# A change to a kernel

A Trainium2 kernel in Tile for eight cores. Each change is traced through the code before it is run; then its result is given, and at the end why.

## The inputs

From the reference program:

~~~python
kernel_name = 'mk_prb_d1_jaxref_r8_040e68'
_drawn_inputs = setup_float32
def setup_float32(seed: int=0):
    np.random.seed(seed)
    _w = jnp.asarray
    def _L0_attn_setup():
        import jax, jax.numpy as jnp
        import numpy as np
        from jax import lax
        B, L, H = (2, 128, 256)
        E, N, TR, K = (512, 16, 128, 4)
        key = jax.random.key(0)
        ks = jax.random.split(key, 10)
        s = lambda d: 1.0 / np.sqrt(d)
        return {'input_states': jax.random.normal(ks[0], (B, L, H), jnp.float32), 'W_in': jax.random.normal(ks[1], (H, 2 * E), jnp.float32) * s(H), 'conv_kernel': jax.random.normal(ks[2], (E, 1, K), jnp.float32) * s(K), 'conv_bias': jax.random.normal(ks[3], (E,), jnp.float32) * 0.01, 'W_x': jax.random.normal(ks[4], (E, TR + 2 * N), jnp.float32) * s(E), 'W_dt': jax.random.normal(ks[5], (TR, E), jnp.float32) * s(TR), 'b_dt': jax.random.normal(ks[6], (E,), jnp.float32) * 0.01, 'W_out': jax.random.normal(ks[7], (E, H), jnp.float32) * s(E), 'A_log': jax.random.uniform(ks[8], (E, N), jnp.float32, 0.0, 2.0), 'D': jax.random.normal(ks[9], (E,), jnp.float32)}
    _L0_attn_in = _L0_attn_setup()
    def _L0_ffn_setup():
        import jax, jax.numpy as jnp
        import numpy as np
        B, S, H, E, K, I = (2, 128, 256, 32, 8, 96)
        key = jax.random.key(0)
        ks = jax.random.split(key, 5)
        scaled = lambda k, shp, fan: jax.random.normal(k, shp, jnp.float32) * fan ** (-0.5)
        return {'hidden_states': jax.random.normal(ks[0], (B, S, H), jnp.float32), 'router_w': scaled(ks[1], (E, H), H), 'w_gate': scaled(ks[2], (E, H, I), H), 'w_up': scaled(ks[3], (E, H, I), H), 'w_down': scaled(ks[4], (E, I, H), I)}
    _L0_ffn_in = _L0_ffn_setup()
    _d = {'L0_attn_input_states': _L0_attn_in['input_states'], 'L0_attn_W_in': _L0_attn_in['W_in'], 'L0_attn_conv_kernel': _L0_attn_in['conv_kernel'], 'L0_attn_conv_bias': _L0_attn_in['conv_bias'], 'L0_attn_W_x': _L0_attn_in['W_x'], 'L0_attn_W_dt': _L0_attn_in['W_dt'], 'L0_attn_b_dt': _L0_attn_in['b_dt'], 'L0_attn_W_out': _L0_attn_in['W_out'], 'L0_attn_A_log': _L0_attn_in['A_log'], 'L0_attn_D': _L0_attn_in['D'], 'L0_ffn_router_w': _L0_ffn_in['router_w'], 'L0_ffn_w_gate': _L0_ffn_in['w_gate'], 'L0_ffn_w_up': _L0_ffn_in['w_up'], 'L0_ffn_w_down': _L0_ffn_in['w_down']}
    _x0 = _d['L0_attn_input_states']
    _d['L0_attn_input_states'] = jax.random.normal(jax.random.fold_in(jax.random.key(0), 1), (16, 256, 256), dtype=_x0.dtype)
    del _x0
    return _d
def setup_float32(seed=0):
    import zlib
    import numpy as np
    out = dict(_drawn_inputs(seed))
    spreads = {}
    factors = {'L0_attn_conv_bias': 8.0, 'L0_attn_b_dt': 22.201}
    for name, (base, spread) in spreads.items():
        noise = np.random.default_rng([zlib.crc32(name.encode()), seed]).standard_normal(out[name].shape)
        drawn = base * np.exp(spread * noise) if base else spread * noise
        out[name] = jnp.asarray(drawn.astype(out[name].dtype))
    for name, factor in factors.items():
        out[name] = (out[name] * factor).astype(out[name].dtype)
    return out
def setup_inputs():
    return {k: jnp.asarray(v).astype(jnp.bfloat16) for k, v in setup_float32(0).items()}
~~~

## The kernel

This version passes the check below. Parts that the changes do not touch are left out, as marked.

~~~python
import concourse.bass as bass
from concourse import mybir
import concourse.tile as tile
from contextlib import ExitStack
from concourse.libnrt import PhysicalAddress, get_dma_mask_from_physical
from concourse.replica_groups import logical_to_physical_core_id
AF = mybir.ActivationFunctionType
ALU = mybir.AluOpType
ENG = mybir.EngineType
BF = mybir.dt.bfloat16
F32 = mybir.dt.float32
AX = mybir.AxisListType
def input_shard_spec():
    return {"L0_attn_input_states": (("core_a", "core_b", "hbm"), None, None)}
def kernel(tc, ins, outs):
# ... lines 16 to 23 left out
    b_dt = ins["L0_attn_b_dt"]
    w_out = ins["L0_attn_W_out"]
    a_log = ins["L0_attn_A_log"]
    d_in = ins["L0_attn_D"]
    rw = ins["L0_ffn_router_w"]
    wg = ins["L0_ffn_w_gate"]
# ... lines 30 to 40 stand in the diff
        tc.sbuf_pool(name="wrk", bufs=2) as wrk,
        tc.psum_pool(name="pbig", bufs=2) as pbig,
        tc.psum_pool(name="pyp", bufs=1) as pyp,
        tc.psum_pool(name="psml", bufs=3) as psml,
# ... lines 45 to 51 stand in the diff
        nc.scalar.dma_start(out=al[:], in_=a_log[:, :].rearrange("(k p) n -> p k n", p=128))
        win = cst.tile([128, 2, 1024], BF, name="win")
        winv = w_in[:, :].rearrange("(k p) e -> p k e", p=128)
        nc.sync.dma_start(out=win[:, :, 0:512], in_=winv[:, :, 0:512])
        wx = cst.tile([128, 4, 160], BF, name="wx")
        nc.sync.dma_start(out=wx[:], in_=w_x[:, :].rearrange("(k p) d -> p k d", p=128))
        wdt = cst.tile([128, 512], BF, name="wdt")
        nc.sync.dma_start(out=wdt[:], in_=w_dt[:, :])
        rw_sb = cst.tile([32, 256], BF, name="rw_sb")
        nc.sync.dma_start(out=rw_sb[:], in_=rw[:, :])
        nc.sync.dma_start(out=win[:, :, 512:1024], in_=winv[:, :, 512:1024])
        wgu_t = cst.tile([128, 4, 2, 2, 8, 96], BF, tag="wgu", name="wgu")
        def load_gu(q):
            es = slice(q * 8, q * 8 + 8)
# ... lines 66 to 69 left out
        load_gu(1)
        wds = cst.tile([128, NT, 256], BF, name="wds")
        wo = cst.tile([128, 4, 256], BF, name="wo")
        epst = cst.tile([128, 1], F32, name="epst")
        nc.vector.memset(epst[:], 1e-5)
        wrm = cst.tile([128, 512], BF, tag="dtT", name="wrm")
# ... lines 76 to 82 stand in the diff
        nc.gpsimd.affine_select(out=idb[:], in_=idb[:], pattern=[[-1, 128]], compare_op=ALU.is_equal,
# ... lines 84 to 113 stand in the diff
        xnb = cst.tile([128, 4, 256], BF, tag="xnb", name="xnb")
        xn = cst.tile([128, 4, 256], F32, tag="dB3", name="xn")
        for j in range(4):
            nc.vector.bn_stats(out=st[:, j, :], in_=x_sb[:, j, :])
# ... lines 118 to 146 stand in the diff
            if et in (3, 0):
                ph = pbig.tile([128, 512], F32, tag="b", name="ph")
            else:
                ph = psml.tile([128, 512], F32, tag="m", name="ph")
            for k in range(2):
                nc.tensor.matmul(ph[:], win[:, k, et * 128:et * 128 + 128], xT[:, k, :], start=(k == 0), stop=(k == 1))
            hv = hid[:, et, :, 3:259]
            pv = ph[:].rearrange("p (b l) -> p b l", b=2)
            if et != 3:
                nc.scalar.copy(out=hv, in_=pv)
            else:
                nc.vector.tensor_copy(out=hv, in_=pv)
        cacc = cst.tile([128, 512], F32, tag="xnb", name="cacc")
        cav = cacc[:].rearrange("p (b l) -> p b l", b=2)
        nc.vector.tensor_scalar(out=cav, in0=hid[:, 3, :, 0:256], scalar1=ckf[:, 0:1], scalar2=None, op0=ALU.mult)
# ... lines 162 to 169 stand in the diff
            else:
                pc = pbig.tile([128, 512], F32, tag="b", name="pc")
            pv = pc[:].rearrange("p (b l) -> p b l", b=2)
# ... lines 173 to 186 stand in the diff
                nc.tensor.matmul(pbo[:, j, :], hs[:, et, j * 128:(j + 1) * 128], wx[:, et, 128:144],
                                 start=(et == 0), stop=(et == 3))
        bo = cst.tile([128, 4, 16], F32, name="bo")
        nc.vector.tensor_copy(out=bo[:], in_=pbo[:])
        dts = cst.tile([128, 4, 512], F32, name="dts")
        u = cst.tile([128, 4, 512], BF, name="u")
        uT = cst.tile([128, 4, 4, 128], BF, name="uT")
        dD = cst.tile([128, 4, 128], BF, name="dD")
        xt32 = cst.tile([128, 2, 512], F32, tag="e4", name="xt32")
        lg = cst.tile([128, 4, 32], F32, name="lg")
        mx = cst.tile([128, 4, 8], F32, name="mx")
# ... lines 198 to 213 stand in the diff
            ps["u", et] = psml.tile([128, 4, 128], BF, tag="m", name="pu")
            for j in range(4):
                nc.tensor.transpose(ps["u", et][:, j, :], u[:, et, j * 128:(j + 1) * 128], idb[:])
        def u_ev(et, eng):
            pu = ps.pop(("u", et))
            if eng is nc.scalar:
                nc.scalar.copy(out=uT[:, et], in_=pu[:])
# ... lines 221 to 241 stand in the diff
        bcv = [cst.tile([128, 2048], BF, name=f"bcv{i}") for i in range(4)]
        for i in range(4):
            nc.sync.dma_start(out=bcv[i][:], in_=cdram[i * 2:i * 2 + 2].rearrange("c b n l -> (c b n l)").unsqueeze(0).broadcast_to([128, 2048]))
        dB = [cst.tile([128, 4, 4, 128], BF, tag=f"dB{i}", name=f"dB{i}") for i in range(3)]
        def build_dB(i):
            if i == 3:
                dB.append(cst.tile([128, 4, 4, 128], BF, tag="dB3", name="dB3"))
            nc.gpsimd.affine_select(out=dB[i][:], in_=bo[:, :, i * 4:i * 4 + 4].unsqueeze(3).broadcast_to([128, 4, 4, 128]),
# ... lines 250 to 261 stand in the diff
                for k in range(2):
                    nc.tensor.matmul(ps["l"][:, j, :], xt32[:, k, j * 128:(j + 1) * 128], rwT[:, k, :], start=(k == 0), stop=(k == 1))
        def router_l2():
            for j in range(4):
                nc.vector.max(out=mx[:, j, :], in_=ps["l"][:, j, :])
            nc.vector.tensor_tensor(out=ex[:], in0=ps["l"][:], in1=mx[:, :, 0:1].broadcast_to([128, 4, 32]), op=ALU.subtract)
            nc.vector.tensor_tensor(out=mk[:], in0=ps["l"][:], in1=mx[:, :, 7:8].broadcast_to([128, 4, 32]), op=ALU.is_ge)
        def router_a():
            nc.scalar.activation(out=ex[:], in_=ex[:], func=AF.Exp)
        def router_p():
            nc.vector.tensor_tensor(out=mk[:], in0=mk[:], in1=ex[:], op=ALU.mult)
            nc.vector.tensor_reduce(out=sm[:], in_=mk[:], axis=AX.X, op=ALU.add)
            nc.vector.reciprocal(out=sm[:], in_=sm[:])
            nc.vector.tensor_tensor(out=wtk[:], in0=mk[:], in1=sm[:].unsqueeze(2).broadcast_to([128, 4, 32]), op=ALU.mult)
        def router_o():
# ... lines 277 to 284 stand in the diff
        wbs = {}
        def load_wb(g2):
            wb = wrk.tile([128, 2, 3, 512], BF, tag="wb", bufs=2, name="wb")
            for q, c, p0, p1 in ((0, 0, 0, 96), (1, 0, 96, 128), (1, 1, 0, 64), (2, 1, 64, 128), (2, 2, 0, 32), (3, 2, 32, 128)):
                nc.sync.dma_start(out=wb[p0:p1, :, c, :], in_=wrv[q, g2 * 2:g2 * 2 + 2, :].unsqueeze(0).broadcast_to([p1 - p0, 2, 512]))
            wbs[g2] = wb
        def gate_mm(et):
            ps["g", et] = psml.tile([128, 512], F32, tag="m", name="pg")
            for k in range(2):
                nc.tensor.matmul(ps["g", et][:], win[:, k, 512 + et * 128:512 + et * 128 + 128], xT[:, k, :], start=(k == 0), stop=(k == 1))
        def gate_act(et):
            nc.scalar.activation(out=sg[:, et, :], in_=ps.pop(("g", et))[:], func=AF.Silu)
        hms = [cst.tile([128, 512], BF, name=f"hm{t}") for t in range(NT)]
        sts = {}
        def moe_mm(t, i):
            q, tt = divmod(t, 6)
            wf = wgu_t[:, q].rearrange("p g k e i -> p g k (e i)")
            gu = psml.tile([128, 512], F32, tag="m", name="gu")
            for k in range(2):
                nc.tensor.matmul(gu[:], wf[:, i, k, tt * 128:(tt + 1) * 128], xT[:, k, :], start=(k == 0), stop=(k == 1))
            ps["m", t, i] = gu
        def moe_u(t):
            nc.scalar.copy(out=hms[t][:], in_=ps.pop(("m", t, 1))[:])
# ... lines 308 to 315 left out
        yg = [cst.tile([128, 512], BF, name=f"yg{i}") for i in range(4)]
        pys = {}
        bus = {}
        hsts = {}
        zs = {}
        def exps(i):
            et, c = divmod(i, 8)
            dv = dts[:, et, :].rearrange("p (b l) -> p b l", b=2)
            if et < 3:
                for n in range(2):
                    nn = c * 2 + n
                    nc.scalar.activation(out=abuf[i % NABUF][:, :, n, 1:256], in_=dv[:, :, 1:256], func=AF.Exp, scale=negA[:, et, nn:nn + 1])
            else:
                av = abuf[i % NABUF][:].rearrange("p b n l -> p (b n) l")
                for n in range(4):
                    nn = (c % 4) * 4 + n
                    nc.scalar.activation(out=av[:, n, 1:256], in_=dv[:, c // 4, 1:256], func=AF.Exp, scale=negA[:, et, nn:nn + 1])
        def pe_bu(i):
            et, c = divmod(i, 8)
            bu = pbig.tile([128, 2, 2, 256], F32, tag="b", name="bu")
            if et < 3:
                d = dB[c // 2]
                n0 = (c % 2) * 2
                for j in range(4):
                    nc.tensor.matmul(bu[:, j // 2, :, (j % 2) * 128:(j % 2) * 128 + 128], uT[:, et, j, :], d[:, j, n0:n0 + 2, :], start=(j % 2 == 0), stop=(j % 2 == 1))
            else:
                d = dB[c % 4]
                for np_ in range(2):
                    for h in range(2):
                        j = (c // 4) * 2 + h
                        nc.tensor.matmul(bu[:, np_, :, h * 128:h * 128 + 128], uT[:, et, j, :], d[:, j, np_ * 2:np_ * 2 + 2, :], start=(h == 0), stop=(h == 1))
            bus[i] = bu
        def scan(i):
            a = abuf[i % NABUF]
            hst = wrk.tile([128, 1024], BF, tag="hst", bufs=8, name="hst")
# ... lines 351 to 360 stand in the diff
                eng.tensor_tensor(out=z[:].rearrange("p (c f) -> p c f", c=2), in0=z[:].rearrange("p (c f) -> p c f", c=2), in1=cv, op=ALU.mult)
            zs[i] = z
        def pe_y(i):
            et, c = divmod(i, 8)
            if c == 0:
                pys[et] = pyp.tile([128, 512], F32, tag="y", name="py")
# ... lines 367 to 373 stand in the diff
            else:
                b0 = (c // 4) * 256
                if c % 4 == 0:
                    nc.tensor.matmul(pys[et][:, b0:b0 + 256], dD[:, et, :], hs[:, et, b0:b0 + 256], start=True, stop=False)
                for n in range(4):
                    nc.tensor.matmul(pys[et][:, b0:b0 + 256], idb[:], z[:, n * 256:n * 256 + 256], start=False, stop=(c % 4 == 3 and n == 3))
        def gating(et, lo=0, hi=512):
            nc.vector.tensor_tensor(out=yg[et][:, lo:hi], in0=pys[et][:, lo:hi], in1=sg[:, et, lo:hi], op=ALU.mult)
        pos = {}
        def out_begin(jp):
            pos[jp] = psml.tile([128, 512], F32, tag="m", name="po")
            nc.tensor.matmul(pos[jp][:], idb[:], x_sb[:, jp * 2:jp * 2 + 2, :].rearrange("p j h -> p (j h)"), start=True, stop=False)
        def out_moe(jp, t):
            for jj in range(2):
                j = jp * 2 + jj
                nc.tensor.matmul(pos[jp][:, jj * 256:jj * 256 + 256], hms[t][:, j * 128:(j + 1) * 128], wds[:, t, :], start=False, stop=False)
        def out_ssm(jp, et):
            for jj in range(2):
                j = jp * 2 + jj
                nc.tensor.matmul(pos[jp][:, jj * 256:jj * 256 + 256], yg[et][:, j * 128:(j + 1) * 128], wo[:, et, :],
# ... lines 394 to 415 left out
        PE_, ACT_, DVE_, POOL_, SP_ = "PE", "ACT", "DVE", "POOL", "SP"
        handle = {PE_: nc.tensor, ACT_: nc.scalar, DVE_: nc.vector, POOL_: nc.gpsimd, SP_: nc.sync}
        ops = {}
        def op(name, engs, deps, fn, prio, alloc=None, table=None, at=0.0):
            ops[name] = dict(name=name, engs=engs, deps=list(deps), fn=fn, prio=prio, alloc=alloc, table=table, at=at, readers=[])
        def reads(tile_op, reader):
            ops[tile_op]["readers"].append(reader)
        def load_rest():
# ... lines 424 to 430 stand in the diff
        for i in range(4):
            op(("dB", i), {POOL_: 1.94}, [], lambda e, i=i: build_dB(i), (0, 3, 8, 12)[i])
# ... lines 433 to 439 stand in the diff
        for et in range(4):
# ... lines 441 to 456 stand in the diff
            op(("wb", g), {SP_: 4.0}, ["rs"] + ([("w", t) for t in range(g * 6 - 12, g * 6 - 6)] if g >= 2 else []),
               lambda e, g=g: load_wb(g), 10 * g)
        op("rest", {SP_: 3.0}, [("wb", 1)], lambda e: load_rest(), 15)
# ... lines 460 to 466 stand in the diff
            op(("ga", t), {ACT_: 0.48}, [("gmm2", t)], lambda e, t=t: moe_g(t), 1100 + t, table="silu", alloc="sgt")
            reads(("gmm2", t), ("ga", t))
            op(("h", t), {DVE_: 0.335}, [("ga", t), ("uc", t)], lambda e, t=t: moe_h(t), 300 + t)
            reads(("ga", t), ("h", t))
# ... lines 471 to 480 stand in the diff
            reads(("S", i), ("y", i))
            op(("y", i), {PE_: 0.55}, [("z", i)] + ([("y", i - 1)] if i else []) + ([("yg", et - 1)] if c == 0 and et else []) + ["dD"],
               lambda e, i=i: pe_y(i), -50 + i)
        for et in range(3):
            op(("yg", et), {DVE_: 0.61}, [("y", et * 8 + 7), ("gact", et)], lambda e, et=et: gating(et), -150)
        for b in range(2):
            op(("yg", 3 + b), {DVE_: 0.34}, [("y", 27 + 4 * b), ("gact", 3)], lambda e, b=b: gating(3, b * 256, b * 256 + 256), -150)
            op(("ob", b), {PE_: 0.25}, [("ga", NT - 1)] if b else [("ga", OB0)], lambda e, b=b: out_begin(b), 1190 + b * 10, alloc="m")
            for t in range(NT):
                op(("po", b, t), {PE_: 0.27}, [("ob", b), ("w", t), "rest"], lambda e, b=b, t=t: out_moe(b, t), 1200 + b * 100 + t)
            for et in range(3):
                op(("os", b, et), {PE_: 0.27}, [("ob", b), ("yg", et), "rest"], lambda e, b=b, et=et: out_ssm(b, et), 1200 + b * 100 + 50 + et)
            op(("os", b, 3), {PE_: 0.27}, [("yg", 3 + b)] + [("po", b, t) for t in range(NT)] + [("os", b, et) for et in range(3)],
               lambda e, b=b: out_ssm(b, 3), -150)
            op(("mine", b), {ACT_: 0.49}, [("os", b, 3)],
               lambda e, b=b: nc.scalar.copy(out=mine[:, b * 512:b * 512 + 512], in_=pos[b][:]), -200, table="any")
            reads(("ob", b), ("mine", b))
            op(("send", b), {POOL_: 0.1}, [("mine", b), "open"], lambda e, b=b: send(b), -200)
        op("open", {POOL_: 0.1}, wgu_free, lambda e: open_gather(), -200)
        live = {"m": [], "b": [], "hst": [], "sgt": []}
        caps = {"m": 3, "b": 2, "hst": 8, "sgt": 6}
# ... lines 502 to 514 stand in the diff
                if d not in done:
                    return None
                t = max(t, done[d] + (0.0 if on[d] == eng else LAT))
            if o["alloc"]:
                held = []
                for owner in live[o["alloc"]]:
                    ends = [done.get(x) for x in ops[owner]["readers"]]
                    held.append(None if None in ends else max(ends) + LAT)
                if len(held) >= caps[o["alloc"]]:
                    if sum(h is None for h in held) >= caps[o["alloc"]]:
                        return None
                    known = sorted(h for h in held if h is not None)
                    t = max(t, known[len(held) - caps[o["alloc"]]] if len(known) > len(held) - caps[o["alloc"]] else 1e9)
            return t
        def place(o, eng, start, dur):
            nonlocal table
            o["fn"](handle[eng])
            left.discard(o["name"])
            done[o["name"]] = start + dur
            on[o["name"]] = eng
            free[eng] = start + dur
            if o["alloc"]:
                held = live[o["alloc"]]
                for owner in list(held):
                    ends = [done.get(x) for x in ops[owner]["readers"]]
                    if None not in ends and max(ends) <= start:
                        held.remove(owner)
                held.append(o["name"])
        def silu_ready():
            if batch >= len(BATCH):
                return False
            n_e = sum(("E", i) in done for i in range(32))
            n_s = sum(("S", i) in done and done[("S", i)] <= now for i in range(32))
# ... lines 548 to 553 stand in the diff
                    continue
                cands = []
                n_e = sum(("E", i) in done for i in range(32))
                n_s = sum(("S", i) in done and done[("S", i)] <= now + 1e-9 for i in range(32))
                in_batch = batch < len(BATCH) and table == "silu"
                hi = bounds[batch] if batch < len(BATCH) else NT
                for name in left:
                    o = ops[name]
                    if eng not in o["engs"]:
                        continue
                    if isinstance(name, tuple) and name[0] in ("gmm2", "gmm") and not in_batch:
                        if not (batch < len(BATCH) and silu_ready()):
# ... lines 566 to 570 left out
                    if eng == ACT_ and o["table"] == "exp" and in_batch:
                        continue
                    if eng == ACT_ and o["table"] == "silu" and not in_batch and not silu_ready():
                        continue
                    at = ready_at(o, eng)
                    if at is None or at > now + 1e-9:
                        continue
                    prio = o["prio"]
                    if eng == PE_ and in_batch and isinstance(name, tuple) and name[0] in ("gmm", "gmm2"):
                        prio = -60 if sum(("S", x) in done and ("y", x) not in done for x in range(32)) < 6 else 1100
                    if eng == ACT_ and isinstance(name, tuple):
                        if name[0] == "E":
                            prio = name[1] + (0 if name[1] - n_s < AHEAD else 2000)
                    if eng == DVE_ and POOL_ in o["engs"]:
                        waiting = sum(1 for x in left if POOL_ in ops[x]["engs"] and DVE_ in ops[x]["engs"]
                                      and (ready_at(ops[x], POOL_) or 1e9) <= now)
                        if free[POOL_] < now + 0.8 and waiting < 2:
                            continue
                        if waiting >= 4:
                            prio = -120
                    cands.append((prio, str(name), o))
                if not cands:
# ... lines 593 to 599 stand in the diff
            if batch < len(BATCH) and table == "silu" and all(("ga", t) in done for t in range(bounds[batch])) and all(("gact", e) in done for g in gates_in[:batch + 1] for e in g):
                batch += 1
                table = "silu0"
                continue
            nxt = [f for f in free.values() if f > now + 1e-9] + [d + LAT for d in done.values() if d + LAT > now + 1e-9] + [d for d in done.values() if d > now + 1e-9] + [o["at"] for o in (ops[x] for x in left) if o["at"] > now + 1e-9]
            now = min(nxt) if nxt else now + 1.0
            assert now < 400, sorted(map(str, left))
        coll.close()
~~~

## The check

Each version is built for the chip and then run in the instruction-level simulator with its race detector on. The run must end, and the outputs must be finite and agree with the reference within bounds. A version can fail by a data race, a semaphore race, a deadlock, NaN or inf, wrong values, a read of memory that it has not written, or a refusal by the build. The simulator fills memory that was never written with NaN and refuses most reads of bytes that still belong to an earlier tile. Tile gives a tile its slot at its first write; tiles of one tag take their slots in the order in which the code first writes them, while other ready work may be reordered; a deadlock over slots is found when the kernel is built.

## Change 1, to the kernel above

~~~diff
--- before.py
+++ after.py
@@ -30,11 +30,12 @@
     wu = ins["L0_ffn_w_up"]
     wd = ins["L0_ffn_w_down"]
     NT = 24
-    BATCH = [8, 16]
-    LEAD = [4, 4]
+    BATCH = [10, 14]
+    LEAD = [3, 3]
     AHEAD = 4
-    OB0 = 16
-    BCV = 24.5
+    OB0 = 18
+    BCV = 22.5
+    SPE = 0
     NABUF = 10
     with (
         tc.sbuf_pool(name="cst", bufs=1) as cst,
@@ -45,7 +46,9 @@
         tc.manual_schedule(engines={ENG.Activation, ENG.SP, ENG.PE, ENG.DVE, ENG.Pool}),
     ):
         x_sb = cst.tile([128, 4, 256], BF, name="x_sb")
-        nc.sync.dma_start(out=x_sb[:], in_=x[:, :, :].rearrange("b (s p) h -> p (b s) h", p=128))
+        xv = x[:, :, :].rearrange("b (s p) h -> p (b s) h", p=128)
+        nc.sync.dma_start(out=x_sb[:, 0:2], in_=xv[:, 0:2])
+        nc.scalar.dma_start(out=x_sb[:, 2:4], in_=xv[:, 2:4])
         ck = cst.tile([128, 4, 4], BF, name="ck")
         nc.gpsimd.dma_start(out=ck[:], in_=conv_k[:, :, :].rearrange("(k p) o t -> p k (o t)", p=128))
         al = cst.tile([128, 4, 16], BF, name="al")
@@ -76,7 +79,7 @@
         nc.vector.memset(wrm[:], 0.0)
         for i in range(2):
             pwm = psml.tile([128, 512], F32, tag="m", name="pwm")
-            for _ in range(8):
+            for _ in range(6):
                 nc.tensor.matmul(pwm[:], wrm[:, 0:128], wrm[:], start=True, stop=True)
         idb = cst.tile([128, 128], BF, name="idb")
         nc.gpsimd.memset(idb[:], 1.0)
@@ -84,30 +87,15 @@
                                 fill=0.0, base=0, channel_multiplier=1)
         cb = cst.tile([128, 4], BF, name="cb")
         nc.gpsimd.dma_start(out=cb[:], in_=conv_b[:].rearrange("(k p) -> p k", p=128), allow_slow_non_contiguous=True)
+        bdt = cst.tile([128, 4], BF, name="bdt")
+        nc.gpsimd.dma_start(out=bdt[:], in_=b_dt[:].rearrange("(k p) -> p k", p=128), allow_slow_non_contiguous=True)
+        dsk = cst.tile([128, 4], BF, name="dsk")
+        nc.gpsimd.dma_start(out=dsk[:], in_=d_in[:].rearrange("(k p) -> p k", p=128), allow_slow_non_contiguous=True)
         hid = cst.tile([128, 4, 2, 259], BF, tag="e4", name="hid")
         nc.gpsimd.memset(hid[:, :, :, 0:3], 0.0)
         idf = cst.tile([128, 128], F32, name="idf")
         nc.gpsimd.tensor_copy(out=idf[:], in_=idb[:])
         abuf = [cst.tile([128, 2, 2, 256], BF, name=f"abuf{i}") for i in range(NABUF)]
-        for a in abuf:
-            nc.gpsimd.memset(a[:, :, :, 0:1], 0.0)
-        cdg = cst.tile([128, 12, 128], BF, tag="c4", name="cdg")
-        nc.gpsimd.affine_select(out=cdg[:], in_=ck[:, 0:3].rearrange("p k t -> p (k t)").unsqueeze(2).broadcast_to([128, 12, 128]),
-                                pattern=[[0, 12], [-1, 128]], compare_op=ALU.is_equal, fill=0.0,
-                                base=0, channel_multiplier=1)
-        bdt = cst.tile([128, 4], BF, name="bdt")
-        nc.gpsimd.dma_start(out=bdt[:], in_=b_dt[:].rearrange("(k p) -> p k", p=128), allow_slow_non_contiguous=True)
-        dsk = cst.tile([128, 4], BF, name="dsk")
-        nc.gpsimd.dma_start(out=dsk[:], in_=d_in[:].rearrange("(k p) -> p k", p=128), allow_slow_non_contiguous=True)
-        ckf = cst.tile([128, 4], F32, name="ckf")
-        nc.gpsimd.tensor_copy(out=ckf[:], in_=ck[:, 3, :])
-        cbf = cst.tile([128, 4], F32, name="cbf")
-        nc.gpsimd.tensor_copy(out=cbf[:], in_=cb[:])
-        wxc = cst.tile([128, 4, 16], BF, name="wxc")
-        nc.gpsimd.tensor_copy(out=wxc[:].rearrange("p k (n c) -> p k n c", n=2),
-                              in_=wx[:, :, 144:160].rearrange("p k (c n) -> p k n c", n=2))
-        bdtf = cst.tile([128, 4], F32, name="bdtf")
-        nc.gpsimd.tensor_copy(out=bdtf[:], in_=bdt[:])
         st = cst.tile([128, 4, 6], F32, name="st")
         mv = cst.tile([128, 4, 2], F32, name="mv")
         rstd = cst.tile([128, 4], F32, name="rstd")
@@ -118,29 +106,46 @@
         for j in range(4):
             nc.vector.bn_aggr(out=mv[:, j, :], in_=st[:, j, :])
         negA = cst.tile([128, 4, 16], F32, name="negA")
-        nc.scalar.activation(out=negA[:], in_=al[:], func=AF.Exp)
-        nc.gpsimd.tensor_scalar(out=negA[:], in0=negA[:], scalar1=-1.0, scalar2=None, op0=ALU.mult)
-        ve = cst.tile([128, 4], F32, name="ve")
-        tn = cst.tile([128, 4], F32, name="tn")
         tch = cst.tile([128, 1], F32, name="tch")
         nc.scalar.activation(out=tch[:], in_=epst[:], func=AF.Sqrt)
         nc.scalar.activation(out=rstd[:], in_=mv[:, :, 1], func=AF.Sqrt, bias=epst[:], scale=1.0)
-        nc.scalar.activation(out=tch[:], in_=epst[:], func=AF.Silu)
-        nc.vector.tensor_scalar(out=ve[:], in0=mv[:, :, 1], scalar1=1e-5, scalar2=-0.5, op0=ALU.add, op1=ALU.mult)
+        nc.scalar.activation(out=negA[:], in_=al[:], func=AF.Exp)
         nc.vector.reciprocal(out=rstd[:], in_=rstd[:])
-        nc.vector.tensor_tensor(out=tn[:], in0=rstd[:], in1=rstd[:], op=ALU.mult)
-        nc.vector.tensor_tensor(out=tn[:], in0=tn[:], in1=ve[:], op=ALU.mult)
-        nc.vector.scalar_tensor_tensor(out=rstd[:], in0=tn[:], scalar=1.5, in1=rstd[:], op0=ALU.add, op1=ALU.mult)
-        for j in range(4):
-            nc.vector.tensor_scalar(out=xnb[:, j, :], in0=x_sb[:, j, :], scalar1=mv[:, j, 0:1],
-                                    scalar2=rstd[:, j:j + 1], op0=ALU.subtract, op1=ALU.mult)
+        def normalize(eng, j, to):
+            eng.tensor_scalar(out=to[:, j, :], in0=x_sb[:, j, :], scalar1=mv[:, j, 0:1],
+                              scalar2=rstd[:, j:j + 1], op0=ALU.subtract, op1=ALU.mult)
+        normalize(nc.gpsimd, 3, xnb)
+        for j in range(3):
+            normalize(nc.vector, j, xnb)
+        cdg = cst.tile([128, 12, 128], BF, tag="c4", name="cdg")
+        nc.gpsimd.affine_select(out=cdg[:], in_=ck[:, 0:3].rearrange("p k t -> p (k t)").unsqueeze(2).broadcast_to([128, 12, 128]),
+                                pattern=[[0, 12], [-1, 128]], compare_op=ALU.is_equal, fill=0.0,
+                                base=0, channel_multiplier=1)
+        nc.gpsimd.tensor_scalar(out=negA[:], in0=negA[:], scalar1=-1.0, scalar2=None, op0=ALU.mult)
+        for a in abuf:
+            nc.gpsimd.memset(a[:, :, :, 0:1], 0.0)
+        ckf = cst.tile([128, 4], F32, name="ckf")
+        nc.gpsimd.tensor_copy(out=ckf[:], in_=ck[:, 3, :])
+        cbf = cst.tile([128, 4], F32, name="cbf")
+        nc.gpsimd.tensor_copy(out=cbf[:], in_=cb[:])
+        wxc = cst.tile([128, 4, 16], BF, name="wxc")
+        nc.gpsimd.tensor_copy(out=wxc[:].rearrange("p k (n c) -> p k n c", n=2),
+                              in_=wx[:, :, 144:160].rearrange("p k (c n) -> p k n c", n=2))
+        bdtf = cst.tile([128, 4], F32, name="bdtf")
+        nc.gpsimd.tensor_copy(out=bdtf[:], in_=bdt[:])
         xT = cst.tile([128, 2, 512], BF, name="xT")
         pts = [psml.tile([128, 512], BF, tag="m", name="pt") for k in range(2)]
         for j in range(4):
             for k in range(2):
                 nc.tensor.transpose(pts[k][:, j * 128:(j + 1) * 128], xnb[:, j, k * 128:(k + 1) * 128], idb[:])
+        rwT = cst.tile([128, 2, 32], F32, name="rwT")
+        prw = psml.tile([128, 2, 32], BF, tag="m", name="prw")
+        for k in range(2):
+            nc.tensor.transpose(prw[:, k, :], rw_sb[:, k * 128:(k + 1) * 128], idb[0:32, 0:32])
         nc.scalar.copy(out=xT[:, 0, :], in_=pts[0][:])
+        nc.scalar.activation(out=tch[:], in_=epst[:], func=AF.Silu)
         nc.vector.tensor_copy(out=xT[:, 1, :], in_=pts[1][:])
+        nc.vector.tensor_copy(out=rwT[:], in_=prw[:])
         hs = cst.tile([128, 4, 512], BF, name="hs")
         sg = cst.tile([128, 4, 512], BF, name="sg")
         for et in (3, 0, 1, 2):
@@ -162,8 +167,7 @@
         for t in range(1, 4):
             nc.vector.scalar_tensor_tensor(out=cav, in0=hid[:, 3, :, t:t + 256], scalar=ckf[:, t:t + 1], in1=cav, op0=ALU.mult, op1=ALU.add)
         for j in range(4):
-            nc.vector.tensor_scalar(out=xn[:, j, :], in0=x_sb[:, j, :], scalar1=mv[:, j, 0:1],
-                                    scalar2=rstd[:, j:j + 1], op0=ALU.subtract, op1=ALU.mult)
+            normalize(nc.vector, j, xn)
         for et in range(3):
             if et % 2 == 0:
                 pc = psml.tile([128, 512], F32, tag="m", name="pc")
@@ -173,14 +177,18 @@
             for t in range(4):
                 nc.tensor.matmul(pv, cdg[:, et * 4 + t, :], hid[:, et, :, t:t + 256], start=(t == 0), stop=(t == 3))
             nc.scalar.activation(out=hs[:, et, :], in_=pc[:], func=AF.Silu, bias=cbf[:, et:et + 1], scale=1.0)
-            if et == 0:
+            if et == 1:
                 nc.scalar.activation(out=hs[:, 3, :], in_=cacc[:], func=AF.Silu, bias=cbf[:, 3:4], scale=1.0)
         nc.scalar.activation(out=tch[:], in_=epst[:], func=AF.Softplus)
         dtT = cst.tile([128, 512], BF, tag="dtT", name="dtT")
         pd = psml.tile([128, 512], F32, tag="m", name="pd")
-        for et in (0, 3, 1, 2):
-            nc.tensor.matmul(pd[:], wx[:, et, 0:128], hs[:, et, :], start=(et == 0), stop=(et == 2))
-        nc.vector.tensor_copy(out=dtT[:], in_=pd[:])
+        HALF = (slice(0, 256), slice(256, 512))
+        pdb = pbig.tile([128, 512], F32, tag="b", name="pdb")
+        for et in (0, 1, 3, 2):
+            for hf, pp in zip(HALF, (pd, pdb)):
+                nc.tensor.matmul(pp[:, hf], wx[:, et, 0:128], hs[:, et, hf], start=(et == 0), stop=(et == 2))
+        for hf, pp in zip(HALF, (pd, pdb)):
+            nc.vector.tensor_copy(out=dtT[:, hf], in_=pp[:, hf])
         pbo = psml.tile([128, 4, 16], F32, tag="m", name="pbo")
         for j in range(4):
             for et in range(4):
@@ -198,16 +206,16 @@
         ex = cst.tile([128, 4, 32], F32, name="ex")
         mk = cst.tile([128, 4, 32], F32, name="mk")
         sm = cst.tile([128, 4], F32, name="sm")
-        rwT = cst.tile([128, 2, 32], F32, name="rwT")
         wtk = cst.tile([128, 4, 32], BF, name="wtk")
         wT = cst.tile([32, 512], BF, name="wT")
         wdram = nc.dram_tensor("w_scratch", [32, 512], BF)
+        ps = {}
         def router_t(k):
-            pt = pbig.tile([128, 512], F32, tag="b", name="pt32")
+            ps["t", k] = pt = pbig.tile([128, 512], F32, tag="b", name="pt32")
             for j in range(4):
                 nc.tensor.transpose(pt[:, j * 128:(j + 1) * 128], xn[:, j, k * 128:(k + 1) * 128], idf[:])
-            nc.vector.tensor_copy(out=xt32[:, k, :], in_=pt[:])
-        ps = {}
+        def router_x(k):
+            nc.vector.tensor_copy(out=xt32[:, k, :], in_=ps.pop(("t", k))[:])
         def u_mul(et, eng):
             eng.tensor_tensor(out=u[:, et, :], in0=dts[:, et, :], in1=hs[:, et, :], op=ALU.mult)
         def u_tr(et):
@@ -221,21 +229,34 @@
             else:
                 eng.tensor_copy(out=uT[:, et], in_=pu[:])
         def w_dt_mm(et):
-            pd = psml.tile([128, 512], F32, tag="m", name="pd2")
-            nc.tensor.matmul(pd[:], wdt[:, et * 128:(et + 1) * 128], dtT[:], start=True, stop=True)
-            nc.scalar.activation(out=dts[:, et, :], in_=pd[:], func=AF.Softplus, bias=bdtf[:, et:et + 1], scale=1.0)
-        for et in range(4):
+            ps["d", et] = psml.tile([128, 512], F32, tag="m", name="pd2")
+            nc.tensor.matmul(ps["d", et][:], wdt[:, et * 128:(et + 1) * 128], dtT[:], start=True, stop=True)
+        def w_dt_act(et):
+            nc.scalar.activation(out=dts[:, et, :], in_=ps.pop(("d", et))[:], func=AF.Softplus, bias=bdtf[:, et:et + 1], scale=1.0)
+        pd0 = psml.tile([128, 512], F32, tag="m", name="pd2")
+        for hf in HALF:
+            nc.tensor.matmul(pd0[:, hf], wdt[:, 0:128], dtT[:, hf], start=True, stop=True)
+        for hf in HALF:
+            nc.scalar.activation(out=dts[:, 0, hf], in_=pd0[:, hf], func=AF.Softplus, bias=bdtf[:, 0:1], scale=1.0)
+        for et in (1, 2):
             w_dt_mm(et)
+            w_dt_act(et)
+        router_t(0)
+        w_dt_mm(3)
+        w_dt_act(3)
+        for hf in HALF:
+            nc.vector.tensor_tensor(out=u[:, 0, hf], in0=dts[:, 0, hf], in1=hs[:, 0, hf], op=ALU.mult)
+        u_tr(0)
+        router_x(0)
+        for h in range(2):
+            nc.vector.tensor_copy(out=uT[:, 0, 2 * h:2 * h + 2], in_=ps["u", 0][:, 2 * h:2 * h + 2])
+        router_t(1)
+        router_x(1)
         cT = cst.tile([16, 512], BF, name="cT")
         pb = psml.tile([16, 512], F32, tag="m", name="pb")
         for et in range(4):
             nc.tensor.matmul(pb[:], wxc[:, et, :], hs[:, et, :], start=(et == 0), stop=(et == 3))
         nc.vector.tensor_copy(out=cT[:], in_=pb[:])
-        u_mul(0, nc.vector)
-        router_t(0)
-        u_tr(0)
-        u_ev(0, nc.vector)
-        router_t(1)
         cdram = nc.dram_tensor("c_scratch", [8, 2, 2, 256], BF)
         for n in range(2):
             nc.sync.dma_start(out=cdram[:, :, n, :], in_=cT[n * 8:n * 8 + 8, :].rearrange("c (b l) -> c b l", b=2))
@@ -250,12 +271,6 @@
                                     pattern=[[0, 4], [0, 4], [-1, 128]], compare_op=ALU.is_equal, fill=0.0,
                                     base=0, channel_multiplier=1)
         load_gu(2)
-        def router_w():
-            ps["rw"] = psml.tile([128, 2, 32], BF, tag="m", name="prw")
-            for k in range(2):
-                nc.tensor.transpose(ps["rw"][:, k, :], rw_sb[:, k * 128:(k + 1) * 128], idb[0:32, 0:32])
-        def router_w2():
-            nc.vector.tensor_copy(out=rwT[:], in_=ps["rw"][:])
         def router_l():
             ps["l"] = psml.tile([128, 4, 32], F32, tag="m", name="pl")
             for j in range(4):
@@ -277,8 +292,8 @@
             ps["w"] = psml.tile([32, 512], BF, tag="m", name="pw")
             for j in range(4):
                 nc.tensor.transpose(ps["w"][:, j * 128:(j + 1) * 128], wtk[:, j, :], idb[:])
-        def router_o2():
-            nc.vector.tensor_copy(out=wT[:], in_=ps["w"][:])
+        def router_o2(eng):
+            (eng.copy if eng is nc.scalar else eng.tensor_copy)(out=wT[:], in_=ps["w"][:])
         def router_s():
             nc.sync.dma_start(out=wdram[:, :], in_=wT[:])
         wrv = wdram[:, :].rearrange("(g q) t -> q g t", q=4)
@@ -351,10 +366,29 @@
             nc.vector.tensor_tensor_scan(out=hst[:], data0=a[:].rearrange("p b n l -> p (b n l)"), data1=bus.pop(i)[:].rearrange("p b n l -> p (b n l)"),
                                          initial=0.0, op0=ALU.mult, op1=ALU.add)
             hsts[i] = hst
+        def exps_first():
+            dv = dts[:, 0, :].rearrange("p (b l) -> p b l", b=2)
+            for n in range(2):
+                nc.scalar.activation(out=abuf[0][:, n, :, 1:256], in_=dv[:, :, 1:256], func=AF.Exp, scale=negA[:, 0, n:n + 1])
+        def pe_bu_first():
+            bus[0] = bu = pbig.tile([128, 2, 2, 256], F32, tag="b", name="bu")
+            for n in range(2):
+                for j in range(4):
+                    nc.tensor.matmul(bu[:, n, j // 2, (j % 2) * 128:(j % 2) * 128 + 128], uT[:, 0, j, :], dB[0][:, j, n, :], start=(j == 0), stop=(j == 3))
+        def scan_first():
+            hst = wrk.tile([128, 1024], BF, tag="hst", bufs=8, name="hst")
+            bu = bus.pop(0)
+            for n in range(2):
+                nc.vector.tensor_tensor_scan(out=hst[:, n * 512:n * 512 + 512], data0=abuf[0][:, n].rearrange("p b l -> p (b l)"),
+                                             data1=bu[:, n].rearrange("p b l -> p (b l)"), initial=0.0, op0=ALU.mult, op1=ALU.add)
+            hsts[0] = hst
         def cmul(i, eng):
             et, c = divmod(i, 8)
             z = hsts.pop(i)
-            if et < 3:
+            if i == 0:
+                zv = z[:].rearrange("p (n b l) -> p n b l", n=2, b=2)
+                eng.tensor_tensor(out=zv, in0=zv, in1=bcv[0][:, 0:1024].rearrange("p (b n l) -> p n b l", n=2, b=2), op=ALU.mult)
+            elif et < 3:
                 eng.tensor_tensor(out=z[:], in0=z[:], in1=bcv[c // 2][:, (c % 2) * 1024:(c % 2) * 1024 + 1024], op=ALU.mult)
             else:
                 cv = bcv[c % 4][:].rearrange("p (c b f) -> p b c f", c=2, b=2)[:, c // 4]
@@ -367,7 +401,10 @@
             if c == 0 and et < 3:
                 nc.tensor.matmul(pys[et][:], dD[:, et, :], hs[:, et, :], start=True, stop=False)
             z = zs.pop(i)
-            if et < 3:
+            if i == 0:
+                for n in range(2):
+                    nc.tensor.matmul(pys[et][:], idb[:], z[:, n * 512:n * 512 + 512], start=False, stop=False)
+            elif et < 3:
                 for n in range(2):
                     nc.tensor.matmul(pys[et][:].rearrange("p (b l) -> p b l", b=2), idb[:], z[:].rearrange("p (b n l) -> p n b l", b=2, n=2)[:, n],
                                      start=False, stop=(c == 7 and n == 1))
@@ -424,7 +461,7 @@
             load_gu(3)
             nc.sync.dma_start(out=wds[:], in_=wd[:, :, :].rearrange("e i h -> (e i) h").rearrange("(t p) h -> p t h", p=128))
             nc.sync.dma_start(out=wo[:], in_=w_out[:, :].rearrange("(k p) h -> p k h", p=128))
-        T0 = 15.7
+        T0 = 14.7
         op("dD", {POOL_: 0.6}, [], lambda e: nc.gpsimd.affine_select(
             out=dD[:], in_=dsk[:].unsqueeze(2).broadcast_to([128, 4, 128]), pattern=[[0, 4], [-1, 128]],
             compare_op=ALU.is_equal, fill=0.0, base=0, channel_multiplier=1), 6)
@@ -433,7 +470,7 @@
         for et in range(4):
             if et == 0:
                 continue
-            op(("u", et), {POOL_: 1.11}, [], lambda e, et=et: u_mul(et, e), (-400, 5, 30, 50)[et], at=T0 + 0.57 * et)
+            op(("u", et), {POOL_: 1.11}, [], lambda e, et=et: u_mul(et, e), (-400, 5, 30, 50)[et])
             op(("utr", et), {PE_: 0.45}, [("u", et)], lambda e, et=et: u_tr(et), (-400, 20, 120, 200)[et], alloc="m")
             op(("uev", et), {ACT_: 0.48}, [("utr", et)], lambda e, et=et: u_ev(et, e), (-400, 20, 120, 200)[et], table="any")
             reads(("utr", et), ("uev", et))
@@ -441,16 +478,13 @@
             op(("gmm", et), {PE_: 0.53}, [], lambda e, et=et: gate_mm(et), 1000 + et, alloc="m")
             op(("gact", et), {ACT_: 0.48}, [("gmm", et)], lambda e, et=et: gate_act(et), 1000 + et, table="silu")
             reads(("gmm", et), ("gact", et))
-        op("rw", {PE_: 0.25}, [], lambda e: router_w(), -150, alloc="m")
-        op("rw2", {DVE_: 0.13}, ["rw"], lambda e: router_w2(), -300)
-        reads("rw", "rw2")
-        op("rl", {PE_: 1.8}, ["rw2", ("bu", 1)], lambda e: router_l(), -150, alloc="m")
+        op("rl", {PE_: 1.8}, [("bu", 1)], lambda e: router_l(), -150, alloc="m")
         op("rl2", {DVE_: 1.2}, ["rl", ("S", 0)], lambda e: router_l2(), -300)
         reads("rl", "rl2")
         op("ra", {ACT_: 0.2}, ["rl2"], lambda e: router_a(), -300, table="exp")
         op("rp", {DVE_: 0.95}, ["ra"], lambda e: router_p(), -300)
-        op("ro", {PE_: 0.3}, ["rp"], lambda e: router_o(), 25, alloc="m")
-        op("ro2", {DVE_: 0.33}, ["ro"], lambda e: router_o2(), -300)
+        op("ro", {PE_: 0.3}, ["rp"], lambda e: router_o(), -150, alloc="m")
+        op("ro2", {ACT_: 0.45, DVE_: 0.33}, ["ro"], lambda e: router_o2(e), -300, table="any")
         reads("ro", "ro2")
         op("rs", {SP_: 2.2}, ["ro2"], lambda e: router_s(), 0)
         for g in range(4):
@@ -460,7 +494,7 @@
         wgu_free = []
         for t in range(NT):
             for i, nm in ((1, "umm"), (0, "gmm2")):
-                op((nm, t), {PE_: 0.53}, ([("gact", 3)] if i == 0 and t >= BATCH[0] else []) + (["rest"] if t >= 18 else []), lambda e, t=t, i=i: moe_mm(t, i), (900 if i else 1100) + t, alloc="m")
+                op((nm, t), {PE_: 0.53}, ([("gact", 3)] if i == 0 and t >= BATCH[0] else []) + (["rest"] if t >= 18 else []) + [], lambda e, t=t, i=i: moe_mm(t, i), (900 if i else 1100) + t, alloc="m")
                 wgu_free.append((nm, t))
             op(("uc", t), {ACT_: 0.48}, [("umm", t)], lambda e, t=t: moe_u(t), 900 + t, table="any")
             reads(("umm", t), ("uc", t))
@@ -471,10 +505,10 @@
             op(("w", t), {POOL_: 1.11, DVE_: 0.335}, [("h", t), ("wb", t // 6)], lambda e, t=t: moe_w(t, e), 600 + t)
         for i in range(32):
             et, c = divmod(i, 8)
-            op(("E", i), {ACT_: 1.23 if et < 3 else 1.6}, ([("S", i - NABUF)] if i >= NABUF else []), lambda e, i=i: exps(i), 100 + i, table="exp")
+            op(("E", i), {ACT_: 1.23 if et < 3 else 1.6}, ([("S", i - NABUF)] if i >= NABUF else []), lambda e, i=i: exps(i) if i else exps_first(), 100 + i, table="exp")
             op(("bu", i), {PE_: 0.55}, ([("uev", et)] if et else []) + [("dB", (c // 2) if et < 3 else c % 4)] + ([("bu", i - 1)] if i else []),
-               lambda e, i=i: pe_bu(i), (-100 if i > 1 else -200) + i, alloc="b")
-            op(("S", i), {DVE_: 2.19}, [("E", i), ("bu", i)] + ([("S", i - 1)] if i else []), lambda e, i=i: scan(i), -100 + i, alloc="hst")
+               lambda e, i=i: pe_bu(i) if i else pe_bu_first(), (-100 if i > 1 else -200) + i, alloc="b")
+            op(("S", i), {DVE_: 2.19}, [("E", i), ("bu", i)] + ([("S", i - 1)] if i else []), lambda e, i=i: scan(i) if i else scan_first(), -100 + i, alloc="hst")
             reads(("bu", i), ("S", i))
             q = (c // 2) if et < 3 else c % 4
             op(("z", i), {POOL_: 2.08, DVE_: 0.61} if i not in (27, 31) else {DVE_: 0.61}, [("S", i)], lambda e, i=i: cmul(i, e), (i if i not in (27, 31) else -200), at=BCV + 1.6 * q)
@@ -502,13 +536,13 @@
         LAT = 0.12
         done = {}
         on = {}
-        free = {PE_: 19.4, ACT_: 17.9, DVE_: 19.6, POOL_: 14.6, SP_: 17.0}
-        table = "softplus"
+        free = {PE_: 16.4, ACT_: 17.8, DVE_: 16.5, POOL_: 14.0, SP_: 17.5}
+        table = "exp"
         batch = 0
         bounds = [sum(BATCH[:k + 1]) for k in range(len(BATCH))]
         gates_in = [tuple(range(4))] + [()] * (len(BATCH) - 1)
         left = set(ops)
-        now = 14.6
+        now = 14.0
         def ready_at(o, eng):
             t = o["at"]
             for d in o["deps"]:
@@ -548,6 +582,10 @@
             lo = bounds[batch - 1] if batch else 0
             us = all(("uc", t) in done for t in range(lo, bounds[batch] - 2))
             return us and (n_e == 32 or n_e - n_s >= LEAD[batch])
+        place(ops["dB", 0], POOL_, 14.1, 1.94)
+        place(ops["bu", 0], PE_, 17.8, 0.55)
+        place(ops["E", 0], ACT_, 18.1, 1.23)
+        place(ops["S", 0], DVE_, 18.83, 2.24)
         while left:
             for eng in (DVE_, ACT_, PE_, POOL_, SP_):
                 if free[eng] > now + 1e-9:
@@ -593,7 +631,7 @@
                     continue
                 _, _, o = min(cands, key=lambda c: c[:2])
                 start = now
-                if eng == ACT_ and o["table"] in ("exp", "silu") and o["table"] != table:
+                if eng == ACT_ and o["table"] in ("exp", "silu", "softplus") and o["table"] != table:
                     start += 1.28
                     table = o["table"]
                 place(o, eng, start, o["engs"][eng])
~~~

### Trace

1. The diff in order.
 - Constants: BATCH 10/14, LEAD, OB0, BCV, and an unused SPE.
 - x_sb loads as two halves, on SP and ACT. Warm-up matmuls fall to 6 per tile.
 - The bdt and dsk DMAs move up. The abuf memsets, cdg, ckf, cbf, wxc and bdtf move after normalization.
 - negA's Exp moves after the Sqrt, and the ve/tn refinement goes. `normalize` puts j=3 on Pool.
 - rwT/prw (tag m) move ahead of the projections.
 - hs[:,3] is produced after et 1. The dt matmul splits into pd (m) and pdb (b). The first dt slice, u and uT go by halves, and router_t/router_x separate.
 - `exps_first`, `pe_bu_first` and `scan_first` lay item 0 out as (n b l). cmul and pe_y follow for i==0.
 - Op table: rw/rw2 go, ro2 may use ACT, four ops are placed by hand, and clock constants change.

2. x_sb: `xv[:, 0:2]` and `xv[:, 2:4]` cover all four rows of dimension 1, with no overlap. bn_stats reads come after both, and Tile tracks the writes. Closed.

3. Does the removed refinement or the moved setup leave a reader without a writer? The printed lines use ve and tn only in the removed block. rstd is Sqrt(var + 1e-5), then reciprocal. The Trainium skill measures Sqrt at up to 58 ULP on [1,2), a relative error near 1e-5 or less. That is far below bf16 rounding, and a common positive factor per token leaves the expert order essentially alone. negA: Exp on ACT, then times -1 on Pool, both before E0. ckf, cbf, wxc and bdtf are written on Pool before cacc, the hs activations, pb and Softplus in code order.

4. Can the new Pool order cycle? Pool runs normalize 3 (waits for rstd), cdg, negA (waits for ACT Exp), memsets, then small copies. DVE produces rstd before any wait on Pool's later ckf. ACT issues Exp before the xT copy. Every edge points backward, so there is no cycle. The Pool operands are all SBUF: x_sb, mv, rstd, xnb.

5. Tag m, first writes: pwm, pwm, pt0, pt1, prw, ph(1), ph(2), pc(0), pc(2), pd, pbo, pd0, pd2(1), pd2(2), pd2(3), pu0, pb; three slots. prw needs one of the warm-up slots, whose matmuls stand earlier on PE. ph(1) needs pt0, read by the ACT copy. pbo needs pc(0), pd0 needs pc(2), pd2(1) needs pd (DVE half copies), pd2(2) needs pbo (bo copy), pd2(3) needs pd0, pu0 needs pd2(1), pb needs pd2(2). In DVE's order the dtT and bo copies precede the u multiplies, so no reader waits for a later PE tile.

6. Tag b, two slots: ph(3), ph(0), pc(1), pdb, pt32(0), pt32(1), bu0. pt32(0) follows pc(1), read by hs1 on ACT. pt32(1) follows pdb, read by the dtT copy. bu0 follows pt32(0), read by router_x(0). That copy precedes S0 on DVE and depends only on earlier PE work. Closed. xt32 shares e4 with hid, whose last readers are the conv matmuls and cacc, all earlier.

7. dt accumulation order is (0,1,3,2), start at et 0, stop at et 2. ACT order is hs0, hs1, hs3, hs2, so nothing waits backward. pd takes columns 0:256 and pdb takes 256:512; they are separate tiles, hence separate banks, so the interleaved starts do not clear each other's bits. Only the written half of each is read. pd0 has two start=True matmuls in one bank, but neither accumulates; per the Trainium skill, first_mm clears bits and not data, so the first half survives.

8. Item 0, PSUM. bu is [128,2,2,256] fp32 = 4 KiB, two banks, with bank n = index n. `bu[:, n, j // 2, (j % 2) * 128:...]` for j=0..3 gives columns 0, 128, 256, 384 of bank n. j=0 starts and clears the bank; j=1..3 meet clear bits and overwrite disjoint columns. rhs is `dB[0][:, j, n, :]`, [128,128], the right state.

9. Item 0, scan. exps_first writes abuf[0][:, n, :, 1:256] with negA[:,0,n], a [128,2,255] pattern. Column 0 of all four rows is zero from the memset. Each scan takes 512 elements (b l), and zeros at 0 and 256 restart the recurrence. Both hst halves, 0:512 and 512:1024, are written. E10 reuses abuf[0] in the old layout after S0; column 0 stays zero in either layout.

10. Item 0, product. z is (n b l). bcv[0][:, 0:1024] is (b n l) for c=0 and is viewed as n b l, so the axes agree. pe_y adds z[:, 0:512] and z[:, 512:1024], each (b l), onto py after dD's start=True matmul. Items 1 and up keep their old branch.

11. Hand placement: dB0, bu0, E0 and S0 are issued in that order, one per queue, and lead each engine's remaining list. E0's inputs (dts 0, negA) and bu0's (uT 0, dB0) precede them in code. `left.discard` removes them, and done/on are filled, so bu1, S1 and z0 see their dependencies.

12. Do BATCH 10/14 and OB0 18 jam the list scheduler? Bounds are [10, 24]. Batch 0 needs uc 0..7 and a lead of 3. ga fills at most 6 sgt, freed by h, whose uc exist for t<8; only t=8, 9 may still lack umm, and those two cannot fill six. Batch 2 needs uc 10..21, leaving only 22 and 23. ob0 takes one m after ga 18 and ob1 another after ga 23, leaving one slot for any last umm. wb 2 waits on w 0..5, which are in batch 0, and wb 3 on w 6..11, with 10 and 11 in batch 2; uc does not depend on wb 2 or wb 3, so silu_ready is not held by them. Lines 566 to 570 are left out.

13. Router: rl drops rw2, since rwT is now written by DVE early from prw; "rw" is named nowhere else in the printed lines. router_o2 picks copy on ACT or tensor_copy on DVE, both legal from PSUM into SBUF wT. u's `at` goes, but Tile still orders it after dts. Estimated times change only order and, for the ops that list two engines, the engine.

14. No step reached a failure. The riskiest new access is item 0's transposed layout, closed by the matching `"p (b n l) -> p n b l"` view and pe_y's contiguous halves. The remaining risk lies in slot cycles over tags m and b and in the tuned list schedule. The forecast is a pass.

Verdict before the run: it passes the check (chance of passing: 84 in 100).

### Result

The version passed the check.

## Why change 1 passed

A near version deadlocked:

~~~text
concourse.bass_interp.DeadlockException: Deadlock detected!
Tile dB3_436 (needed by I-437, InstTensorScalarAffineSelect from kernel.py::257) is waiting for a slot of tag 'dB3' (without tag= or offset=, a tile's tag is its name) of pool 'cst' (bufs=1); all of that tag's slots are held by xn_183.
If the tiles on a line above must be live at the same time, raise bufs= for their tag or give some of them another tag.
Core 0, ins I-450, InstTensorTensor from kernel.py::383 deadlocked waiting for instruction I-437, InstTensorScalarAffineSelect from kernel.py::257 to start in instruction I-450
[cut]
~~~

From that version to this one (the hunks that bear on the fault; 13 others are left out):

~~~diff
--- before.py
+++ after.py
@@ -235,13 +239,22 @@
         for hf in HALF:
             nc.scalar.activation(out=dts[:, 0, hf], in_=pd0[:, hf], func=AF.Softplus, bias=bdtf[:, 0:1], scale=1.0)
+        for et in (1, 2):
+            w_dt_mm(et)
+            w_dt_act(et)
+        router_t(0)
+        w_dt_mm(3)
+        w_dt_act(3)
+        for hf in HALF:
+            nc.vector.tensor_tensor(out=u[:, 0, hf], in0=dts[:, 0, hf], in1=hs[:, 0, hf], op=ALU.mult)
+        u_tr(0)
+        router_x(0)
+        for h in range(2):
+            nc.vector.tensor_copy(out=uT[:, 0, 2 * h:2 * h + 2], in_=ps["u", 0][:, 2 * h:2 * h + 2])
+        router_t(1)
+        router_x(1)
         cT = cst.tile([16, 512], BF, name="cT")
         pb = psml.tile([16, 512], F32, tag="m", name="pb")
         for et in range(4):
             nc.tensor.matmul(pb[:], wxc[:, et, :], hs[:, et, :], start=(et == 0), stop=(et == 3))
-        for hf in HALF:
-            nc.vector.tensor_tensor(out=u[:, 0, hf], in0=dts[:, 0, hf], in1=hs[:, 0, hf], op=ALU.mult)
-        u_tr(0)
-        for h in range(2):
-            nc.vector.tensor_copy(out=uT[:, 0, 2 * h:2 * h + 2], in_=ps["u", 0][:, 2 * h:2 * h + 2])
         nc.vector.tensor_copy(out=cT[:], in_=pb[:])
         cdram = nc.dram_tensor("c_scratch", [8, 2, 2, 256], BF)
@@ -468,8 +471,5 @@
             if et == 0:
                 continue
-            op(("dt", et), {PE_: 0.27}, [("E", SPE - 3)], lambda e, et=et: w_dt_mm(et), -160, alloc="m")
-            op(("sp", et), {ACT_: 0.57}, [("E", SPE - 1)] + [("dt", k) for k in (1, 2, 3)], lambda e, et=et: w_dt_act(et), -500 + et, table="softplus")
-            reads(("dt", et), ("sp", et))
-            op(("u", et), {POOL_: 1.11}, [("sp", et)], lambda e, et=et: u_mul(et, e), (-400, 5, 30, 50)[et])
+            op(("u", et), {POOL_: 1.11}, [], lambda e, et=et: u_mul(et, e), (-400, 5, 30, 50)[et])
             op(("utr", et), {PE_: 0.45}, [("u", et)], lambda e, et=et: u_tr(et), (-400, 20, 120, 200)[et], alloc="m")
             op(("uev", et), {ACT_: 0.48}, [("utr", et)], lambda e, et=et: u_ev(et, e), (-400, 20, 120, 200)[et], table="any")
@@ -479,12 +479,5 @@
             op(("gact", et), {ACT_: 0.48}, [("gmm", et)], lambda e, et=et: gate_act(et), 1000 + et, table="silu")
             reads(("gmm", et), ("gact", et))
-        for k in range(2):
-            op(("pt", k), {PE_: 0.53}, [("sp", 3)], lambda e, k=k: router_t(k), -150, alloc="m")
-            op(("xt", k), {ACT_: 0.48}, [("pt", k)], lambda e, k=k: router_x(k), -300, table="any")
-            reads(("pt", k), ("xt", k))
-        op("rw", {PE_: 0.25}, [("sp", 3)], lambda e: router_w(), -150, alloc="m")
-        op("rw2", {ACT_: 0.12}, ["rw"], lambda e: router_w2(), -300, table="any")
-        reads("rw", "rw2")
-        op("rl", {PE_: 1.8}, ["rw2", ("xt", 0), ("xt", 1)], lambda e: router_l(), -150, alloc="m")
+        op("rl", {PE_: 1.8}, [("bu", 1)], lambda e: router_l(), -150, alloc="m")
         op("rl2", {DVE_: 1.2}, ["rl", ("S", 0)], lambda e: router_l2(), -300)
         reads("rl", "rl2")
~~~

The fragile place is tag `dB3` in pool `cst` (bufs=1): `xn` holds its slot until `router_t`, which reads `xn`, has run for both k. `build_dB(3)` takes that slot for `dB3`, but its op, `op(("dB", i), {POOL_: 1.94}, []`, has no dependency, so the list scheduler may put it anywhere on Pool. In this version `router_t(0)` and `router_t(1)` stand in straight code ahead of the op table. Every reader of `xn` is therefore ahead of all scheduled work on PE and waits only for earlier work.

In the near version the same calls were ops `("pt", k)` that waited for `("sp", 3)`, and `sp` in turn for `("E", SPE - 1)`. The scheduler did not know that `dB3` needed them. The message says that I-437, `build_dB`'s affine_select, waits for the slot held by `xn_183`, and that I-450 waits for I-437 to start. I-450 is likely `cmul`'s item-0 multiply queued behind it on Pool. The likely closing edge, not named, is that `("y", 0)` on PE waits for that product and stands ahead of the transposes. The slot rule comes from the message; the protection comes from code order. Being found by Tile, the deadlock leaves no program for a chip.

The trace in hindsight. The forecast was right. One label is wrong: step 12 numbers the first batch 0 but calls the second, whose index is 1, "Batch 2"; its ranges are right. Steps 5 and 6 decided most of it: the slot walks over tags m and b recount correctly, with `pt32` after pc(1) and pdb, and bu0 after pt32(0). Step 6 saw `router_t` only for its PSUM slots; the trace did not test `xn`, its reader, or tag `dB3`, which is where the near version broke, and step 14 named only tags m and b as the remaining slot risk. Step 12 rests in part on lines left out. The result settles the doubts in step 14 over the slots and the list schedule for the simulator and the build; it shows nothing of the chip.

To carry over. When a reader of a tile in a one-slot tag is moved into or out of a list schedule, check that the op writing the tag's next tile depends on that reader, or that the reader stands in code before every scheduled op.
